# Staging of the parameter chunks: depth and order of the raw-weight buffer, and sharing of the low-part subtractions between VectorE and GpSimd

A Trainium2 kernel in raw Bass, reviewed for correctness before it was run.

## The reference

~~~python
import numpy as np
import jax
import jax.numpy as jnp
def _softmax(x, axis=-1):
    return jax.nn.softmax(x, axis=axis)
def _gelu(x):
    return jax.nn.gelu(x, approximate=True)
def _silu(x):
    return jax.nn.silu(x)
def _sigmoid(x):
    return jax.nn.sigmoid(x)
def _layernorm(x, axis=-1, eps=1e-05):
    m = jnp.mean(x, axis=axis, keepdims=True)
    v = jnp.var(x, axis=axis, keepdims=True)
    return (x - m) / jnp.sqrt(v + eps)
def _scatter_add(tgt, idx, src, axis=0):
    return tgt.at[idx].add(src)
def _segment_sum(src, seg, n):
    return jax.ops.segment_sum(src, seg, n)
kernel_name = 'mk_dlrm_tower_d1_rec_r8_8f5d8a'
def setup_inputs(seed: int=0):
    np.random.seed(seed)
    _w = jnp.asarray
    def _rec_inputs():
        import jax
        import jax.numpy as jnp
        _tk = jax.random.key(seed)
        dense_ctx = jax.random.normal(jax.random.fold_in(_tk, 190), (512, 16), jnp.float32)
        ids = jnp.stack([jax.random.randint(jax.random.fold_in(_tk, 200 + f), (512,), 0, v, jnp.int32) for f, v in enumerate([1000, 1250, 1250, 1250, 125000, 1000, 125000, 125000, 1000, 1250, 1000, 1000, 1000, 1250, 1250, 12500, 1250, 12500, 12500, 1000, 1000, 12500, 1250, 1000, 1250, 1000, 12500, 1000, 1250, 12500, 12500, 1250, 1250, 1000, 1000, 1000, 1250, 1250, 1000, 1250])], axis=1)
        tbl_0 = 0.05 * jax.random.normal(jax.random.fold_in(_tk, 500 + 0), (1000, 64), jnp.float32)
        tbl_1 = 0.05 * jax.random.normal(jax.random.fold_in(_tk, 500 + 1), (1250, 64), jnp.float32)
        tbl_2 = 0.05 * jax.random.normal(jax.random.fold_in(_tk, 500 + 2), (1250, 64), jnp.float32)
        tbl_3 = 0.05 * jax.random.normal(jax.random.fold_in(_tk, 500 + 3), (1250, 64), jnp.float32)
        tbl_4 = 0.05 * jax.random.normal(jax.random.fold_in(_tk, 500 + 4), (125000, 64), jnp.float32)
        tbl_5 = 0.05 * jax.random.normal(jax.random.fold_in(_tk, 500 + 5), (1000, 64), jnp.float32)
        tbl_6 = 0.05 * jax.random.normal(jax.random.fold_in(_tk, 500 + 6), (125000, 64), jnp.float32)
        tbl_7 = 0.05 * jax.random.normal(jax.random.fold_in(_tk, 500 + 7), (125000, 64), jnp.float32)
        tbl_8 = 0.05 * jax.random.normal(jax.random.fold_in(_tk, 500 + 8), (1000, 64), jnp.float32)
        tbl_9 = 0.05 * jax.random.normal(jax.random.fold_in(_tk, 500 + 9), (1250, 64), jnp.float32)
        tbl_10 = 0.05 * jax.random.normal(jax.random.fold_in(_tk, 500 + 10), (1000, 64), jnp.float32)
        tbl_11 = 0.05 * jax.random.normal(jax.random.fold_in(_tk, 500 + 11), (1000, 64), jnp.float32)
        tbl_12 = 0.05 * jax.random.normal(jax.random.fold_in(_tk, 500 + 12), (1000, 64), jnp.float32)
        tbl_13 = 0.05 * jax.random.normal(jax.random.fold_in(_tk, 500 + 13), (1250, 64), jnp.float32)
        tbl_14 = 0.05 * jax.random.normal(jax.random.fold_in(_tk, 500 + 14), (1250, 64), jnp.float32)
        tbl_15 = 0.05 * jax.random.normal(jax.random.fold_in(_tk, 500 + 15), (12500, 64), jnp.float32)
        tbl_16 = 0.05 * jax.random.normal(jax.random.fold_in(_tk, 500 + 16), (1250, 64), jnp.float32)
        tbl_17 = 0.05 * jax.random.normal(jax.random.fold_in(_tk, 500 + 17), (12500, 64), jnp.float32)
        tbl_18 = 0.05 * jax.random.normal(jax.random.fold_in(_tk, 500 + 18), (12500, 64), jnp.float32)
        tbl_19 = 0.05 * jax.random.normal(jax.random.fold_in(_tk, 500 + 19), (1000, 64), jnp.float32)
        tbl_20 = 0.05 * jax.random.normal(jax.random.fold_in(_tk, 500 + 20), (1000, 64), jnp.float32)
        tbl_21 = 0.05 * jax.random.normal(jax.random.fold_in(_tk, 500 + 21), (12500, 64), jnp.float32)
        tbl_22 = 0.05 * jax.random.normal(jax.random.fold_in(_tk, 500 + 22), (1250, 64), jnp.float32)
        tbl_23 = 0.05 * jax.random.normal(jax.random.fold_in(_tk, 500 + 23), (1000, 64), jnp.float32)
        tbl_24 = 0.05 * jax.random.normal(jax.random.fold_in(_tk, 500 + 24), (1250, 64), jnp.float32)
        tbl_25 = 0.05 * jax.random.normal(jax.random.fold_in(_tk, 500 + 25), (1000, 64), jnp.float32)
        tbl_26 = 0.05 * jax.random.normal(jax.random.fold_in(_tk, 500 + 26), (12500, 64), jnp.float32)
        tbl_27 = 0.05 * jax.random.normal(jax.random.fold_in(_tk, 500 + 27), (1000, 64), jnp.float32)
        tbl_28 = 0.05 * jax.random.normal(jax.random.fold_in(_tk, 500 + 28), (1250, 64), jnp.float32)
        tbl_29 = 0.05 * jax.random.normal(jax.random.fold_in(_tk, 500 + 29), (12500, 64), jnp.float32)
        tbl_30 = 0.05 * jax.random.normal(jax.random.fold_in(_tk, 500 + 30), (12500, 64), jnp.float32)
        tbl_31 = 0.05 * jax.random.normal(jax.random.fold_in(_tk, 500 + 31), (1250, 64), jnp.float32)
        tbl_32 = 0.05 * jax.random.normal(jax.random.fold_in(_tk, 500 + 32), (1250, 64), jnp.float32)
        tbl_33 = 0.05 * jax.random.normal(jax.random.fold_in(_tk, 500 + 33), (1000, 64), jnp.float32)
        tbl_34 = 0.05 * jax.random.normal(jax.random.fold_in(_tk, 500 + 34), (1000, 64), jnp.float32)
        tbl_35 = 0.05 * jax.random.normal(jax.random.fold_in(_tk, 500 + 35), (1000, 64), jnp.float32)
        tbl_36 = 0.05 * jax.random.normal(jax.random.fold_in(_tk, 500 + 36), (1250, 64), jnp.float32)
        tbl_37 = 0.05 * jax.random.normal(jax.random.fold_in(_tk, 500 + 37), (1250, 64), jnp.float32)
        tbl_38 = 0.05 * jax.random.normal(jax.random.fold_in(_tk, 500 + 38), (1000, 64), jnp.float32)
        tbl_39 = 0.05 * jax.random.normal(jax.random.fold_in(_tk, 500 + 39), (1250, 64), jnp.float32)
        _rk = jax.random.fold_in(_tk, 7)
        W_top1 = 0.0354441 * jax.random.normal(jax.random.fold_in(_tk, 801), (796, 512), jnp.float32)
        W_top2 = 0.0441942 * jax.random.normal(jax.random.fold_in(_tk, 802), (512, 256), jnp.float32)
        W_top3 = 0.0625 * jax.random.normal(jax.random.fold_in(_tk, 803), (256, 1), jnp.float32)
        b_top1 = jnp.zeros((512,), jnp.float32)
        b_top2 = jnp.zeros((256,), jnp.float32)
        return (dense_ctx, ids, tbl_0, tbl_1, tbl_2, tbl_3, tbl_4, tbl_5, tbl_6, tbl_7, tbl_8, tbl_9, tbl_10, tbl_11, tbl_12, tbl_13, tbl_14, tbl_15, tbl_16, tbl_17, tbl_18, tbl_19, tbl_20, tbl_21, tbl_22, tbl_23, tbl_24, tbl_25, tbl_26, tbl_27, tbl_28, tbl_29, tbl_30, tbl_31, tbl_32, tbl_33, tbl_34, tbl_35, tbl_36, tbl_37, tbl_38, tbl_39, W_top1, b_top1, W_top2, b_top2, W_top3)
    dense_ctx, ids, tbl_0, tbl_1, tbl_2, tbl_3, tbl_4, tbl_5, tbl_6, tbl_7, tbl_8, tbl_9, tbl_10, tbl_11, tbl_12, tbl_13, tbl_14, tbl_15, tbl_16, tbl_17, tbl_18, tbl_19, tbl_20, tbl_21, tbl_22, tbl_23, tbl_24, tbl_25, tbl_26, tbl_27, tbl_28, tbl_29, tbl_30, tbl_31, tbl_32, tbl_33, tbl_34, tbl_35, tbl_36, tbl_37, tbl_38, tbl_39, W_top1, b_top1, W_top2, b_top2, W_top3 = _rec_inputs()
    def _L0_rec_setup():
        import jax, jax.numpy as jnp
        import numpy as np
        B, N, E = (1024, 40, 64)
        P = N * (N - 1) // 2
        def _pair_indices(n):
            row, col = ([], [])
            for i in range(n - 1):
                for j in range(i + 1, n):
                    row.append(i)
                    col.append(j)
            return (np.asarray(row), np.asarray(col))
        key = jax.random.key(seed)
        k1, k2 = jax.random.split(key)
        inputs = jax.random.normal(k1, (B, N, E), dtype=jnp.float32)
        std = float(np.sqrt(2.0 / (E + E)))
        param = jax.random.normal(k2, (E, P, E), dtype=jnp.float32) * std
        return {'inputs': inputs, 'param': param}
    _L0_rec_all = _L0_rec_setup()
    _L0_rec_in = {k: v for k, v in _L0_rec_all.items() if k in ('param',)}
    del _L0_rec_all
    return {'dense_ctx': dense_ctx, 'ids': ids, 'tbl_0': tbl_0, 'tbl_1': tbl_1, 'tbl_2': tbl_2, 'tbl_3': tbl_3, 'tbl_4': tbl_4, 'tbl_5': tbl_5, 'tbl_6': tbl_6, 'tbl_7': tbl_7, 'tbl_8': tbl_8, 'tbl_9': tbl_9, 'tbl_10': tbl_10, 'tbl_11': tbl_11, 'tbl_12': tbl_12, 'tbl_13': tbl_13, 'tbl_14': tbl_14, 'tbl_15': tbl_15, 'tbl_16': tbl_16, 'tbl_17': tbl_17, 'tbl_18': tbl_18, 'tbl_19': tbl_19, 'tbl_20': tbl_20, 'tbl_21': tbl_21, 'tbl_22': tbl_22, 'tbl_23': tbl_23, 'tbl_24': tbl_24, 'tbl_25': tbl_25, 'tbl_26': tbl_26, 'tbl_27': tbl_27, 'tbl_28': tbl_28, 'tbl_29': tbl_29, 'tbl_30': tbl_30, 'tbl_31': tbl_31, 'tbl_32': tbl_32, 'tbl_33': tbl_33, 'tbl_34': tbl_34, 'tbl_35': tbl_35, 'tbl_36': tbl_36, 'tbl_37': tbl_37, 'tbl_38': tbl_38, 'tbl_39': tbl_39, 'W_top1': W_top1, 'b_top1': b_top1, 'W_top2': W_top2, 'b_top2': b_top2, 'W_top3': W_top3, 'L0_rec_param': _L0_rec_in['param']}
def reference(dense_ctx, ids, tbl_0, tbl_1, tbl_2, tbl_3, tbl_4, tbl_5, tbl_6, tbl_7, tbl_8, tbl_9, tbl_10, tbl_11, tbl_12, tbl_13, tbl_14, tbl_15, tbl_16, tbl_17, tbl_18, tbl_19, tbl_20, tbl_21, tbl_22, tbl_23, tbl_24, tbl_25, tbl_26, tbl_27, tbl_28, tbl_29, tbl_30, tbl_31, tbl_32, tbl_33, tbl_34, tbl_35, tbl_36, tbl_37, tbl_38, tbl_39, W_top1, b_top1, W_top2, b_top2, W_top3, L0_rec_param):
    import jax
    import jax.numpy as jnp
    def _L0_rec_ref(inputs, param):
        import jax, jax.numpy as jnp
        import numpy as np
        B, N, E = (1024, 40, 64)
        P = N * (N - 1) // 2
        def _pair_indices(n):
            row, col = ([], [])
            for i in range(n - 1):
                for j in range(i + 1, n):
                    row.append(i)
                    col.append(j)
            return (np.asarray(row), np.asarray(col))
        n = inputs.shape[1]
        rowidx, colidx = _pair_indices(n)
        p = inputs[:, rowidx]
        q = inputs[:, colidx]
        out = jnp.einsum('bie,fie,bif->bi', p, param, q)
        return out[:, None, :]
    e = jnp.stack([tbl_0[ids[:, 0]], tbl_1[ids[:, 1]], tbl_2[ids[:, 2]], tbl_3[ids[:, 3]], tbl_4[ids[:, 4]], tbl_5[ids[:, 5]], tbl_6[ids[:, 6]], tbl_7[ids[:, 7]], tbl_8[ids[:, 8]], tbl_9[ids[:, 9]], tbl_10[ids[:, 10]], tbl_11[ids[:, 11]], tbl_12[ids[:, 12]], tbl_13[ids[:, 13]], tbl_14[ids[:, 14]], tbl_15[ids[:, 15]], tbl_16[ids[:, 16]], tbl_17[ids[:, 17]], tbl_18[ids[:, 18]], tbl_19[ids[:, 19]], tbl_20[ids[:, 20]], tbl_21[ids[:, 21]], tbl_22[ids[:, 22]], tbl_23[ids[:, 23]], tbl_24[ids[:, 24]], tbl_25[ids[:, 25]], tbl_26[ids[:, 26]], tbl_27[ids[:, 27]], tbl_28[ids[:, 28]], tbl_29[ids[:, 29]], tbl_30[ids[:, 30]], tbl_31[ids[:, 31]], tbl_32[ids[:, 32]], tbl_33[ids[:, 33]], tbl_34[ids[:, 34]], tbl_35[ids[:, 35]], tbl_36[ids[:, 36]], tbl_37[ids[:, 37]], tbl_38[ids[:, 38]], tbl_39[ids[:, 39]]], axis=1)
    z = _L0_rec_ref(e, L0_rec_param)
    z = z.reshape(z.shape[0], -1)
    h = jnp.concatenate([z, dense_ctx], axis=1)
    h = jnp.maximum(h @ W_top1 + b_top1, 0.0)
    h = jnp.maximum(h @ W_top2 + b_top2, 0.0)
    y = h @ W_top3
    return y
_drawn_inputs = setup_inputs
def setup_inputs(seed=0):
    import zlib
    import numpy as np
    out = dict(_drawn_inputs(seed))
    spreads = {'b_top1': (0.0, 0.1), 'b_top2': (0.0, 0.1)}
    factors = {}
    for name, (base, spread) in spreads.items():
        noise = np.random.default_rng([zlib.crc32(name.encode()), seed]).standard_normal(out[name].shape)
        drawn = base * np.exp(spread * noise) if base else spread * noise
        out[name] = jnp.asarray(drawn.astype(out[name].dtype))
    for name, factor in factors.items():
        out[name] = (out[name] * factor).astype(out[name].dtype)
    return out
~~~

## The kernel before

This version passed the check below.

~~~python
from contextlib import ExitStack
import concourse.bass as bass
from concourse import mybir
P = 128
BATCH = 512
TABLES = 40
EMB = 64
DENSE = 16
HID1 = 512
HID2 = 256
BLOCKS = TABLES // 2
ROWBLKS = BATCH // P
QUAD = 32
F32 = mybir.dt.float32
F32R = mybir.dt.float32r
I32 = mybir.dt.int32
ALU = mybir.AluOpType
ACT = mybir.ActivationFunctionType
def plan_steps():
    steps, ends = [], []
    for m in range(BLOCKS):
        steps += [("cross", m, j) for j in range(m)]
        if m % 2:
            steps.append(("diag", m - 1, m))
        ends.append(len(steps))
    return steps, ends
def tile_pairs():
    tiles = []
    for kind, m, j in plan_steps()[0]:
        if kind == "cross":
            tiles += [((2 * j, c), (2 * j + 1, c)) for c in (2 * m, 2 * m + 1)]
        else:
            tiles += [((2 * k, 2 * k + 1), None) for k in (m, j)]
    return tiles
STEPS, BLOCK_END = plan_steps()
NSTEPS = len(STEPS)
CHUNK = 4
CHUNKS = NSTEPS // CHUNK
BATCH_STEPS = 4
ZTILES = 2 * P // QUAD * QUAD // 4
ZSTEPS = ZTILES // 2
ZCHUNKS = -(-NSTEPS // ZSTEPS)
DENSE_ROW = 8
def z_row(tile, odd):
    chunk, at = divmod(tile, ZTILES)
    return chunk * P + (at % 4) * QUAD + 2 * (at // 4) + odd
RAW_SLOTS = 2
W_SLOTS = 3
X_SLOTS = 3
V_SLOTS = 3
PROD_SLOTS = 8
BLOCK_LEAD = 10
POOL_FROM = 60
GATHERS_A_STEP = 2
ROW_SLOTS = 4
def block_prep_at():
    at = {0: [0, 1]}
    for m in range(1, BLOCKS - 1):
        at.setdefault(max(BLOCK_END[m - 1], BLOCK_END[m] - BLOCK_LEAD), []).append(m + 1)
    return at
def chunk_prep_at():
    at = {0: [0, 1]}
    for k in range(2, CHUNKS):
        at.setdefault(CHUNK * (k - 2) + 1, []).append(k)
    return at
def gather_after():
    ready = {m: t for t, v in block_prep_at().items() for m in v}
    free_at = [0 if m < ROW_SLOTS else ready[m - ROW_SLOTS] for m in range(BLOCKS)]
    queue = [(m, table, k) for m in range(BLOCKS) for table in range(2) for k in range(ROWBLKS)]
    first = [q for q in queue if free_at[q[0]] < POOL_FROM]
    queue = queue[len(first):]
    at = {POOL_FROM - 1: first}
    for t in range(POOL_FROM, NSTEPS):
        now = [q for q in queue[:GATHERS_A_STEP] if free_at[q[0]] < t]
        queue = queue[len(now):]
        at[t] = now
    assert not queue
    return at
def dlrm_tower(nc, dense_t, ids, tables, weights, w1, b1, w2, b2, w3, ident_in, out):
    assert NSTEPS % CHUNK == 0 and NSTEPS % BATCH_STEPS == 0
    prep_block, prep_chunk = block_prep_at(), chunk_prep_at()
    K1 = ZCHUNKS
    K2 = HID1 // P
    K3 = HID2 // P
    mlp_parts = [(1, k) for k in range(K1)] + [(2, k) for k in range(K2)]
    split_mlp_at = {2 * NSTEPS // 3 + 5 * i: part for i, part in enumerate(mlp_parts)}
    with ExitStack() as ctx:
        def sb(name, shape, dt):
            return ctx.enter_context(nc.sbuf_tensor(name, shape, dt))
        def sem(name):
            return ctx.enter_context(nc.semaphore(name))
        ident = sb("ident", [P, P + 2 * QUAD], F32)
        selector = sb("selector", [P, 2 * QUAD], F32)
        ids_sb = sb("ids_sb", [P, ROWBLKS, TABLES], I32)
        rows = sb("rows", [P, ROW_SLOTS, ROWBLKS, 2, EMB], F32)
        x_t = sb("x_t", [P, BLOCKS, BATCH], F32)
        x_split = sb("x_split", [P, 2, 2, BATCH], F32R)
        x_dup = sb("x_dup", [P, X_SLOTS, 2, 2, BATCH], F32R)
        raw = sb("raw", [P, RAW_SLOTS, CHUNK * P], F32)
        w_high = sb("w_high", [P, 2, CHUNK * P], F32R)
        w_low = sb("w_low", [P, 2, CHUNK * P], F32R)
        w_st = sb("w_st", [P, W_SLOTS, 2, CHUNK * P], F32R)
        prod = sb("prod", [P, PROD_SLOTS, 2, BATCH], F32)
        z_high = sb("z_high", [P, K1, BATCH], F32R)
        z_low = sb("z_low", [P, K1, BATCH], F32R)
        w3_sb = sb("w3_sb", [P, K3], F32)
        b1_sb = sb("b1_sb", [P, K2], F32)
        b2_sb = sb("b2_sb", [P, K3], F32)
        dense_sb = sb("dense_sb", [DENSE, BATCH], F32)
        w1_raw = sb("w1_raw", [P, HID1], F32)
        w1_high = sb("w1_high", [P, K1, HID1], F32R)
        w1_low = sb("w1_low", [P, K1, HID1], F32R)
        w2_raw = sb("w2_raw", [P, HID2], F32)
        w2_high = sb("w2_high", [P, K2, HID2], F32R)
        w2_low = sb("w2_low", [P, K2, HID2], F32R)
        h1 = prod[:, 0:2, :, :].rearrange("p a b n -> p (a b) n")
        h1_high = x_dup[:, 0, :, :, :].rearrange("p a b n -> p (a b) n")
        h1_low = x_dup[:, 1, :, :, :].rearrange("p a b n -> p (a b) n")
        h2 = prod[:, 4, :, :]
        y_sb = prod[0:1, 5, 0, :]
        v_ps = ctx.enter_context(nc.psum_tensor("v_ps", [P, V_SLOTS, 2, BATCH], F32))
        z_ps = ctx.enter_context(nc.psum_tensor("z_ps", [P, BATCH], F32))
        t_ps = ctx.enter_context(nc.psum_tensor("t_ps", [P, BATCH], F32))
        h1_ps = v_ps[:, 0:2, :, :].rearrange("p a b n -> p (a b) n")
        h2_ps = v_ps[:, 2, :, :]
        y_ps = t_ps[0:1, :]
        consts_loaded = sem("consts_loaded")
        ids_loaded = sem("ids_loaded")
        mlp_loaded = sem("mlp_loaded")
        w1_loaded = sem("w1_loaded")
        w2_loaded = sem("w2_loaded")
        gathered = [sem(f"gathered{m}") for m in range(BLOCKS)]
        transposed = sem("transposed")
        x_copied = sem("x_copied")
        x_low_done = sem("x_low_done")
        x_dup_moved = [sem(f"x_dup_moved{i}") for i in range(X_SLOTS)]
        raw_loaded = [sem(f"raw_loaded{i}") for i in range(RAW_SLOTS)]
        w_high_done = sem("w_high_done")
        w_st_high = sem("w_st_high")
        w_low_done = sem("w_low_done")
        w_low_moved = [sem(f"w_low_moved{i}") for i in range(W_SLOTS)]
        v_done = sem("v_done")
        prod_done = sem("prod_done")
        reduced = sem("reduced")
        z_high_done = sem("z_high_done")
        z_low_done = sem("z_low_done")
        w1_high_done = sem("w1_high_done")
        w1_low_done = sem("w1_low_done")
        w2_high_done = sem("w2_high_done")
        w2_low_done = sem("w2_low_done")
        h1_summed = sem("h1_summed")
        h1_done = sem("h1_done")
        h1_high_done = sem("h1_high_done")
        h1_low_done = sem("h1_low_done")
        h2_summed = sem("h2_summed")
        h2_done = sem("h2_done")
        y_summed = sem("y_summed")
        y_done = sem("y_done")
        y_stored = sem("y_stored")
        block = ctx.enter_context(nc.Block())
        def selector_at(tile):
            first = QUAD - 1 - 2 * (tile % ZTILES // 4)
            return selector[:, first:first + QUAD]
        def low_chunk(eng, k):
            eng.wait_ge(w_high_done, k + 1)
            if k >= 2:
                eng.wait_ge(w_low_moved[(k - 2) % W_SLOTS], 32 * ((k - 2) // W_SLOTS + 1))
            eng.tensor_tensor(w_low[:, k % 2, :], raw[:, k % RAW_SLOTS, :], w_high[:, k % 2, :],
                              ALU.subtract).then_inc(w_low_done, 1)
        def low_block(eng, m):
            eng.wait_ge(x_copied, 2 * (m + 1))
            if m >= 2:
                eng.wait_ge(x_dup_moved[(m - 2) % X_SLOTS], 64 * ((m - 2) // X_SLOTS + 1))
            eng.tensor_tensor(x_split[:, m % 2, 1, :], x_t[:, m, :], x_split[:, m % 2, 0, :],
                              ALU.subtract).then_inc(x_low_done, 1)
        @block.sync
        def _(sp):
            sp.dma_start(ids_sb[:, :, :], ids.rearrange("(k p) c -> p k c", p=P)).then_inc(ids_loaded, 16)
            sp.dma_start(ident[:, :], ident_in[:, 0:P + 2 * QUAD]).then_inc(consts_loaded, 16)
            sp.dma_start(selector[:, :], ident_in[:, P + 2 * QUAD:]).then_inc(consts_loaded, 16)
            sp.dma_start(dense_sb[:, :], dense_t).then_inc(consts_loaded, 16)
            def load_raw(k):
                if k >= RAW_SLOTS:
                    sp.wait_ge(w_high_done, k - RAW_SLOTS + 1)
                    sp.wait_ge(w_st_high, 2 * (k - RAW_SLOTS + 1))
                    sp.wait_ge(w_low_done, k - RAW_SLOTS + 1)
                sp.dma_start(raw[:, k % RAW_SLOTS, :], weights[:, k * CHUNK * P:(k + 1) * CHUNK * P]) \
                    .then_inc(raw_loaded[k % RAW_SLOTS], 16)
            def move_low(k):
                sp.wait_ge(w_low_done, k + 1)
                if k >= W_SLOTS:
                    sp.wait_ge(v_done, CHUNK * (k - W_SLOTS + 1))
                sp.dma_start(w_st[EMB:P, k % W_SLOTS, 0, :].bitcast(F32), w_low[0:EMB, k % 2, :].bitcast(F32)) \
                    .then_inc(w_low_moved[k % W_SLOTS], 16)
                sp.dma_start(w_st[0:EMB, k % W_SLOTS, 1, :].bitcast(F32), w_low[EMB:P, k % 2, :].bitcast(F32)) \
                    .then_inc(w_low_moved[k % W_SLOTS], 16)
            def duplicate(m):
                sp.wait_ge(x_copied, 2 * (m + 1))
                sp.wait_ge(x_low_done, m + 1)
                if m >= X_SLOTS:
                    sp.wait_ge(v_done, BLOCK_END[(m - X_SLOTS) | 1])
                for half in range(2):
                    for table in range(2):
                        sp.dma_start(x_dup[half * EMB:(half + 1) * EMB, m % X_SLOTS, table, :, :].bitcast(F32),
                                     x_split[table * EMB:(table + 1) * EMB, m % 2, :, :].bitcast(F32)) \
                            .then_inc(x_dup_moved[m % X_SLOTS], 16)
            for k in range(RAW_SLOTS):
                load_raw(k)
            for t in range(NSTEPS):
                for k in prep_chunk.get(t, []):
                    move_low(k)
                    if k + 1 >= RAW_SLOTS and k + 1 < CHUNKS:
                        load_raw(k + 1)
                for m in prep_block.get(t, []):
                    duplicate(m)
                layer, k = split_mlp_at.get(t + 4, (0, 0))
                if layer:
                    src, dst, loaded, low_done = ((w1, w1_raw, w1_loaded, w1_low_done) if layer == 1 else
                                                  (w2, w2_raw, w2_loaded, w2_low_done))
                    if k >= 1:
                        sp.wait_ge(low_done, k)
                    sp.dma_start(dst[:, :], src[k * P:(k + 1) * P, :]).then_inc(loaded, 16)
                if t == CHUNK:
                    sp.dma_start(b1_sb[:, :], b1).then_inc(mlp_loaded, 16)
                    sp.dma_start(b2_sb[:, :], b2).then_inc(mlp_loaded, 16)
                    sp.dma_start(w3_sb[:, :], w3).then_inc(mlp_loaded, 16)
            sp.wait_ge(y_done, 1)
            sp.dma_start(out, y_sb).then_inc(y_stored, 16)
            sp.wait_ge(y_stored, 16)
        @block.gpsimd
        def _(pool):
            def split_mlp_weights(part):
                layer, k = part
                sb_raw, high, low, high_done, low_done = (
                    (w1_raw, w1_high, w1_low, w1_high_done, w1_low_done) if layer == 1 else
                    (w2_raw, w2_high, w2_low, w2_high_done, w2_low_done))
                pool.wait_ge(high_done, k + 1)
                pool.tensor_tensor(low[:, k, :], sb_raw[:, :], high[:, k, :], ALU.subtract) \
                    .then_inc(low_done, 1)
            pool.wait_ge(ids_loaded, 16)
            for t, gathers in gather_after().items():
                if False:
                    for k in prep_chunk.get(t, []):
                        low_chunk(pool, k)
                    for m in prep_block.get(t, []):
                        low_block(pool, m)
                for m, table, k in gathers:
                    if m >= ROW_SLOTS and table == 0 and k == 0:
                        pool.wait_ge(transposed, m - ROW_SLOTS + 1)
                    c = 2 * m + table
                    pool.indirect_dma_start(
                        rows[:, m % ROW_SLOTS, k, table, :], None, tables[c],
                        bass.IndirectOffsetOnAxis(ap=ids_sb[:, k, c:c + 1], axis=0),
                    ).then_inc(gathered[m], 16)
                if t in split_mlp_at:
                    split_mlp_weights(split_mlp_at[t])
        @block.scalar
        def _(act):
            def split_chunk(k):
                act.wait_ge(raw_loaded[k % RAW_SLOTS], 16 * (k // RAW_SLOTS + 1))
                if k >= 2:
                    act.wait_ge(w_low_done, k - 1)
                nc.scalar.activation(w_high[:, k % 2, :], raw[:, k % RAW_SLOTS, :], ACT.Copy) \
                    .then_inc(w_high_done, 1)
                if k >= W_SLOTS:
                    act.wait_ge(v_done, CHUNK * (k - W_SLOTS + 1))
                for tile in range(2):
                    half = slice(tile * EMB, (tile + 1) * EMB)
                    nc.scalar.activation(w_st[half, k % W_SLOTS, tile, :], raw[half, k % RAW_SLOTS, :],
                                         ACT.Copy).then_inc(w_st_high, 1)
            def copy_block(m):
                act.wait_ge(transposed, m + 1)
                nc.scalar.activation(x_t[:, m, :], t_ps[:, :], ACT.Copy).then_inc(x_copied, 1)
                if m >= 2:
                    act.wait_ge(x_dup_moved[(m - 2) % X_SLOTS], 64 * ((m - 2) // X_SLOTS + 1))
                    act.wait_ge(x_low_done, m - 1)
                nc.scalar.activation(x_split[:, m % 2, 0, :], t_ps[:, :], ACT.Copy).then_inc(x_copied, 1)
            def z_chunk(n):
                act.wait_ge(reduced, min((n + 1) * ZSTEPS, NSTEPS) // BATCH_STEPS)
                nc.scalar.activation(z_high[:, n, :], z_ps[:, :], ACT.Copy).then_inc(z_high_done, 1)
            for t in range(NSTEPS):
                for k in prep_chunk.get(t, []):
                    split_chunk(k)
                for m in prep_block.get(t, []):
                    copy_block(m)
                if t >= ZSTEPS + 4 and (t - 4) % ZSTEPS == 0:
                    z_chunk((t - 4) // ZSTEPS - 1)
                layer, k = split_mlp_at.get(t, (0, 0))
                if layer == 1:
                    act.wait_ge(w1_loaded, 16 * (k + 1))
                    nc.scalar.activation(w1_high[:, k, :], w1_raw[:, :], ACT.Copy).then_inc(w1_high_done, 1)
                if layer == 2:
                    act.wait_ge(w2_loaded, 16 * (k + 1))
                    nc.scalar.activation(w2_high[:, k, :], w2_raw[:, :], ACT.Copy).then_inc(w2_high_done, 1)
            z_chunk(ZCHUNKS - 1)
            act.wait_ge(mlp_loaded, 48)
            for i in range(K2):
                act.wait_ge(h1_summed, i + 1)
                nc.scalar.activation(h1[:, i, :], h1_ps[:, i, :], ACT.Relu, bias=b1_sb[:, i:i + 1]) \
                    .then_inc(h1_done, 1)
                nc.scalar.activation(h1_high[:, i, :], h1_ps[:, i, :], ACT.Relu, bias=b1_sb[:, i:i + 1]) \
                    .then_inc(h1_high_done, 1)
            for i in range(K3):
                act.wait_ge(h2_summed, i + 1)
                nc.scalar.activation(h2[:, i, :], h2_ps[:, i, :], ACT.Relu, bias=b2_sb[:, i:i + 1]) \
                    .then_inc(h2_done, 1)
            act.wait_ge(y_summed, 1)
            nc.scalar.activation(y_sb, y_ps, ACT.Copy).then_inc(y_done, 1)
        @block.vector
        def _(dve):
            def z_chunk(n):
                dve.wait_ge(z_high_done, n + 1)
                nc.vector.tensor_tensor(z_low[:, n, :], z_ps[:, :], z_high[:, n, :], ALU.subtract) \
                    .then_inc(z_low_done, 1)
            def multiply(t):
                kind, m, j = STEPS[t]
                dve.wait_ge(v_done, t + 1)
                if t >= PROD_SLOTS:
                    dve.wait_ge(reduced, (t - PROD_SLOTS) // BATCH_STEPS + 1)
                if kind == "cross":
                    x = x_t[:, j, :].unsqueeze(1).to_broadcast([P, 2, BATCH])
                else:
                    x = x_t[:, m:m + 2, :]
                nc.vector.tensor_tensor(prod[:, t % PROD_SLOTS, :, :], v_ps[:, t % V_SLOTS, :, :], x,
                                        ALU.mult).then_inc(prod_done, 1)
            for t in range(NSTEPS):
                if True:
                    for k in prep_chunk.get(t, []):
                        low_chunk(dve, k)
                    for m in prep_block.get(t, []):
                        low_block(dve, m)
                if t >= ZSTEPS + 4 and (t - 4) % ZSTEPS == 0:
                    z_chunk((t - 4) // ZSTEPS - 1)
                multiply(t)
            z_chunk(ZCHUNKS - 1)
            for i in range(K2):
                dve.wait_ge(h1_done, i + 1)
                dve.wait_ge(h1_high_done, i + 1)
                nc.vector.tensor_tensor(h1_low[:, i, :], h1[:, i, :], h1_high[:, i, :], ALU.subtract) \
                    .then_inc(h1_low_done, 1)
        @block.tensor
        def _(pe):
            def transpose_block(m):
                pe.wait_ge(gathered[m], 16 * 2 * ROWBLKS)
                if m >= 1:
                    pe.wait_ge(x_copied, 2 * m)
                for k in range(ROWBLKS):
                    last = nc.tensor.transpose(
                        t_ps[:, k * P:(k + 1) * P],
                        rows[:, m % ROW_SLOTS, k, :, :].rearrange("p c e -> p (c e)"),
                        ident[:, QUAD:QUAD + P])
                last.then_inc(transposed, 1)
            def bilinear(t):
                kind, m, j = STEPS[t]
                k, at = divmod(t, CHUNK)
                if at == 0:
                    pe.wait_ge(w_st_high, 2 * (k + 1))
                    pe.wait_ge(w_low_moved[k % W_SLOTS], 32 * (k // W_SLOTS + 1))
                newest = max(m, j)
                pe.wait_ge(x_dup_moved[newest % X_SLOTS], 64 * (newest // X_SLOTS + 1))
                if t >= V_SLOTS:
                    pe.wait_ge(prod_done, t - V_SLOTS + 1)
                for tile in range(2):
                    blk, table = (m, tile) if kind == "cross" else ((m, j)[tile], 1)
                    for part in range(2):
                        last = nc.tensor.matmul(
                            v_ps[:, t % V_SLOTS, tile, :],
                            w_st[:, k % W_SLOTS, tile, at * P:(at + 1) * P],
                            x_dup[:, blk % X_SLOTS, table, part, :],
                            start=(part == 0), stop=(part == 1))
                last.then_inc(v_done, 1)
            def reduce_batch(n):
                t0 = n * BATCH_STEPS
                chunk = t0 // ZSTEPS
                pe.wait_ge(prod_done, t0 + BATCH_STEPS)
                if t0 % ZSTEPS == 0 and chunk >= 1:
                    pe.wait_ge(z_high_done, chunk)
                    pe.wait_ge(z_low_done, chunk)
                tiles = min(ZTILES, 2 * NSTEPS - chunk * ZTILES)
                for i in range(2 * BATCH_STEPS):
                    step, tile = t0 + i // 2, 2 * t0 + i
                    quad = tile % 4
                    at = tile % ZTILES
                    dense_follows = quad == 0 and chunk == ZCHUNKS - 1
                    last = nc.tensor.matmul(z_ps[quad * QUAD:(quad + 1) * QUAD, :], selector_at(tile),
                                            prod[:, step % PROD_SLOTS, i % 2, :],
                                            start=(at < 4), stop=(at >= tiles - 4 and not dense_follows))
                if t0 == NSTEPS - BATCH_STEPS:
                    last = nc.tensor.matmul(z_ps[0:QUAD, :],
                                            ident[0:DENSE, QUAD - DENSE_ROW:2 * QUAD - DENSE_ROW],
                                            dense_sb[:, :], start=False, stop=True)
                last.then_inc(reduced, 1)
            pe.wait_ge(consts_loaded, 48)
            for t in range(NSTEPS):
                for m in prep_block.get(t, []):
                    transpose_block(m)
                bilinear(t)
                if t >= V_SLOTS and (t - V_SLOTS) % BATCH_STEPS == BATCH_STEPS - 1:
                    reduce_batch((t - V_SLOTS) // BATCH_STEPS)
            for n in range((NSTEPS - 1 - V_SLOTS - BATCH_STEPS + 1) // BATCH_STEPS + 1, NSTEPS // BATCH_STEPS):
                reduce_batch(n)
            def layer(out_ps, w_hi, w_lo, in_hi, in_lo, chunks, in_ready, summed):
                for n in range(chunks):
                    if in_ready is not None:
                        in_ready(n)
                    for p, (w, x) in enumerate(((w_hi, in_hi), (w_lo, in_hi), (w_hi, in_lo))):
                        last = nc.tensor.matmul(out_ps, w(n), x(n), start=(n == 0 and p == 0),
                                                stop=(n == chunks - 1 and p == 2))
                last.then_inc(summed, 1)
            pe.wait_ge(prod_done, NSTEPS)
            pe.wait_ge(w1_high_done, K1)
            pe.wait_ge(w1_low_done, K1)
            def z_ready(n):
                pe.wait_ge(z_high_done, n + 1)
                pe.wait_ge(z_low_done, n + 1)
            def h1_ready(n):
                pe.wait_ge(h1_high_done, n + 1)
                pe.wait_ge(h1_low_done, n + 1)
            for i in range(K2):
                cols = slice(i * P, (i + 1) * P)
                layer(h1_ps[:, i, :], lambda n: w1_high[:, n, cols], lambda n: w1_low[:, n, cols],
                      lambda n: z_high[:, n, :], lambda n: z_low[:, n, :], K1, z_ready if i == 0 else None,
                      h1_summed)
            pe.wait_ge(w2_high_done, K2)
            pe.wait_ge(w2_low_done, K2)
            for i in range(K3):
                cols = slice(i * P, (i + 1) * P)
                layer(h2_ps[:, i, :], lambda n: w2_high[:, n, cols], lambda n: w2_low[:, n, cols],
                      lambda n: h1_high[:, n, :], lambda n: h1_low[:, n, :], K2, h1_ready if i == 0 else None,
                      h2_summed)
            pe.wait_ge(mlp_loaded, 48)
            pe.wait_ge(x_copied, 2 * BLOCKS)
            for n in range(K3):
                pe.wait_ge(h2_done, n + 1)
                last = nc.tensor.matmul(y_ps, w3_sb[:, n:n + 1], h2[:, n, :], start=(n == 0),
                                        stop=(n == K3 - 1))
            last.then_inc(y_summed, 1)
def kernel(**inputs):
    import numpy as np
    import concourse.bacc as bacc
    from concourse.bass_utils import run_bass_kernel_spmd
    pair_of = {}
    for r in range(TABLES - 1):
        for c in range(r + 1, TABLES):
            pair_of[(r, c)] = len(pair_of)
    tiles = tile_pairs()
    param = np.asarray(inputs["L0_rec_param"])
    npairs = param.shape[1]
    order = np.array([[npairs if rc is None else pair_of[rc] for rc in t] for t in tiles])
    padded = np.concatenate([param, np.zeros((EMB, 1, EMB), param.dtype)], axis=1)
    weights = padded[:, order.reshape(NSTEPS, 2, 2), :]
    weights = np.ascontiguousarray(weights.transpose(2, 0, 1, 3, 4).reshape(P, NSTEPS * P))
    w_top1 = np.asarray(inputs["W_top1"])
    w1 = np.zeros((ZCHUNKS * P, HID1), w_top1.dtype)
    for t, pairs in enumerate(tiles):
        for odd, rc in enumerate(pairs):
            if rc is not None:
                w1[z_row(t, odd)] = w_top1[pair_of[rc]]
    dense_at = (ZCHUNKS - 1) * P + DENSE_ROW
    w1[dense_at:dense_at + DENSE] = w_top1[npairs:]
    consts = np.zeros((P, P + 4 * QUAD), np.float32)
    consts[:, QUAD:QUAD + P] = np.eye(P, dtype=np.float32)
    consts[0:EMB, P + 2 * QUAD + QUAD - 1] = 1.0
    consts[EMB:P, P + 2 * QUAD + QUAD] = 1.0
    arrays = {
        "dense_t": np.ascontiguousarray(np.asarray(inputs["dense_ctx"]).T),
        "ids": np.ascontiguousarray(inputs["ids"]),
        "weights": weights,
        "w1": w1,
        "b1": np.ascontiguousarray(np.asarray(inputs["b_top1"]).reshape(-1, P).T),
        "w2": np.ascontiguousarray(inputs["W_top2"]),
        "b2": np.ascontiguousarray(np.asarray(inputs["b_top2"]).reshape(-1, P).T),
        "w3": np.ascontiguousarray(np.asarray(inputs["W_top3"]).reshape(-1, P).T),
        "consts": consts,
    }
    for c in range(TABLES):
        arrays[f"tbl_{c}"] = np.ascontiguousarray(inputs[f"tbl_{c}"])
    nc = bacc.Bacc("TRN2", target_bir_lowering=False, num_devices=1)
    dram = {name: nc.dram_tensor(name, a.shape, mybir.dt.from_np(a.dtype), kind="ExternalInput").ap()
            for name, a in arrays.items()}
    y = nc.dram_tensor("y", (1, BATCH), F32, kind="ExternalOutput").ap()
    dlrm_tower(nc, dram["dense_t"], dram["ids"], [dram[f"tbl_{c}"] for c in range(TABLES)], dram["weights"],
               dram["w1"], dram["b1"], dram["w2"], dram["b2"], dram["w3"], dram["consts"], y)
    result = run_bass_kernel_spmd(nc, [arrays], core_ids=[0])
    return result.results[0]["y"].reshape(BATCH, 1)
~~~

## The change

The change takes work off VectorE, which multiplies every bilinear result in `v_ps`. From step 60 on, GpSimd computes the float32r low parts of the weight chunks and embedding blocks. The raw-weight buffer grows from two slots to three. The load two chunks ahead is issued before the current low part is moved, so ScalarE finds its next chunk already in SBUF.

~~~diff
--- before.py
+++ after.py
@@ -43,9 +43,9 @@
 DENSE_ROW = 8
 def z_row(tile, odd):
     chunk, at = divmod(tile, ZTILES)
     return chunk * P + (at % 4) * QUAD + 2 * (at // 4) + odd
-RAW_SLOTS = 2
+RAW_SLOTS = 3
 W_SLOTS = 3
 X_SLOTS = 3
 V_SLOTS = 3
 PROD_SLOTS = 8
@@ -207,11 +207,11 @@
             for k in range(RAW_SLOTS):
                 load_raw(k)
             for t in range(NSTEPS):
                 for k in prep_chunk.get(t, []):
+                    if RAW_SLOTS <= k + RAW_SLOTS - 1 < CHUNKS:
+                        load_raw(k + RAW_SLOTS - 1)
                     move_low(k)
-                    if k + 1 >= RAW_SLOTS and k + 1 < CHUNKS:
-                        load_raw(k + 1)
                 for m in prep_block.get(t, []):
                     duplicate(m)
                 layer, k = split_mlp_at.get(t + 4, (0, 0))
                 if layer:
@@ -238,9 +238,9 @@
                 pool.tensor_tensor(low[:, k, :], sb_raw[:, :], high[:, k, :], ALU.subtract) \
                     .then_inc(low_done, 1)
             pool.wait_ge(ids_loaded, 16)
             for t, gathers in gather_after().items():
-                if False:
+                if t >= POOL_FROM:
                     for k in prep_chunk.get(t, []):
                         low_chunk(pool, k)
                     for m in prep_block.get(t, []):
                         low_block(pool, m)
@@ -323,9 +323,9 @@
                     x = x_t[:, m:m + 2, :]
                 nc.vector.tensor_tensor(prod[:, t % PROD_SLOTS, :, :], v_ps[:, t % V_SLOTS, :, :], x,
                                         ALU.mult).then_inc(prod_done, 1)
             for t in range(NSTEPS):
-                if True:
+                if t < POOL_FROM:
                     for k in prep_chunk.get(t, []):
                         low_chunk(dve, k)
                     for m in prep_block.get(t, []):
                         low_block(dve, m)
~~~

## The check

The check is the build for the chip, then a run in the instruction-level simulator with its race detector on. The run must end, and the outputs must be finite and agree with the reference within bounds. The ways it can end:

A. it passes
B. a data race: two accesses to the same memory (SBUF, PSUM or DRAM) that nothing orders, a PSUM bank conflict among them
C. a semaphore race: a wait that different increments can meet, or an increment or clear that is not ordered with a wait and can change what the wait sees
D. deadlock or hang: instructions wait on each other for ever, whether the build finds the cycle, the simulator stops, or the run times out
E. NaN or inf turns up in an output or on the way
F. wrong values: finite, but they differ from the reference by more than the check allows
G. a read of memory that was never written or still holds another tile's data, or an access out of bounds
H. the build refuses the kernel: no space, an operand or instruction that the hardware rules do not allow, or a check of the builder such as low-precision accumulation
I. the chip stops the program with an error

## The review, before the run

**Schedule.** `plan_steps` gives 190 cross and 10 diagonal steps, so NSTEPS is 200 and CHUNKS is 50. ZTILES is 64, ZSTEPS 32 and ZCHUNKS 7. Chunk k ≥ 2 is prepared at t = 4k−7. VectorE therefore keeps chunks 0–16 (t = 57) and blocks 0–11 (t = 50). GpSimd takes chunks 17–49 (from t = 61) and blocks 12–19 (from t = 62). `gather_after()` has keys 59 to 199 without a gap, so no preparation is skipped or done twice.

**SBUF space.** All tensors stay allocated until the ExitStack closes. Bytes per partition:
- ident 768, selector 256, ids 640, rows 8192: 9856.
- x_t 40960, x_split 8192, x_dup 24576: running total 83584.
- raw at three slots 6144, w_high and w_low 8192, w_st 12288: 110208.
- prod 32768, z_high and z_low 28672, w3/b1/b2 32: 171680.
- dense_sb 2048 (its 16 rows still reserve the bytes on every partition), w1_raw 2048, w1_high and w1_low 28672: 204448.
- w2_raw 1024, w2_high and w2_low 8192: 213664.

The Trainium skill's page "SBUF — State Buffer" gives 224 KiB active per partition on trn2, less 16 KiB of DMA-descriptor scratch. That leaves about 208 KiB, or 212992 bytes. With `RAW_SLOTS = 2` the kernel needed 211616 and fitted with 1376 to spare. `RAW_SLOTS = 3` adds 2048 and ends 672 bytes over. The h1, h2 and y tensors are views of prod and x_dup, so they neither add to the sum nor offer anything to recover. This place deserves the least trust, and it would be met while the kernel is built.

**`w_low_done` at the handover.** The semaphore now has two producers. GpSimd's `low_chunk(17)` waits for `w_high_done` ≥ 18 and for chunk 15 to be moved.
- ScalarE's high part of chunk 17 needs raw 17 and `w_low_done` ≥ 16, which only covers chunk 15.
- Earlier in ScalarE's order, chunk 16's w_st copies need `v_done` ≥ 56. That implies only 53 products.
- VectorE does low 16 after `multiply(56)`, so nothing orders low 16 before low 17.

The old SP order hid this: `load_raw(17)` came after `move_low(16)`, which waits for 17 increments. Now `load_raw(k + RAW_SLOTS - 1)` issues raw 17 before `move_low(15)`. `move_low(16)`, waiting for 17, can be met by GpSimd's chunk 17 and then read `w_low[:, 0, :]` before VectorE has written it. This is a real semaphore race with a data race behind it, reached only if the build succeeds.

**Block handover: safe.** `low_block(12)` follows `copy_block(12)`, which follows the transpose placed after `bilinear(61)`. That step waits for 59 products, by which time VectorE's `low_block(11)` is done.

**Raw slot reuse.** `load_raw(k)` waits for the high copy, both w_st copies and the low part of chunk k−3. The counts are right for three slots apart from the handover. The load positions cover chunks 3 to 49 once each, after the first three.

**Deadlock: none found.** GpSimd's gathers for blocks up to 15 need only `transposed` ≥ 12. Gathers 16–19 start at t = 63, 75, 89 and 103, after the transposes that free their row slots. The MLP splits run from t = 133 and wait on earlier SP and ScalarE work.

**PSUM and rules.** v_ps, z_ps and t_ps fill all 16 KiB as before. The moved subtractions touch only SBUF, so GpSimd's lack of PSUM access does not matter. The operand dtypes match the subtractions GpSimd already performs in `split_mlp_weights`.

**Numerics.** The arithmetic and layouts are unchanged.

Chances: A 3%, B 7%, C 17%, D 1%, E 1%, F 1%, G 1%, H 68%, I 1%.
Forecast: H

## The result

The version was refused by the build.

~~~text
AssertionError: ran out of SBUF while allocating tensor w2_low (dt.float32r[128, 4, 256]); need 4096B, have 3200B (base=226144, top=229344)
  line 482, in kernel: dlrm_tower(nc, dram["dense_t"], dram["ids"], [dram[f"tbl_{c}"] for c in range(TABLES)], dram["weights"],
  line 115, in dlrm_tower: w2_low = sb("w2_low", [P, K2, HID2], F32R)
  line 89, in sb: return ctx.enter_context(nc.sbuf_tensor(name, shape, dt))
~~~

## The repair

A later version passed the same check. Against the failing version:

~~~diff
--- before.py
+++ after.py
@@ -110,7 +110,7 @@
         w1_raw = sb("w1_raw", [P, HID1], F32)
         w1_high = sb("w1_high", [P, K1, HID1], F32R)
         w1_low = sb("w1_low", [P, K1, HID1], F32R)
-        w2_raw = sb("w2_raw", [P, HID2], F32)
+        w2_raw = w1_raw[:, 0:HID2]
         w2_high = sb("w2_high", [P, K2, HID2], F32R)
         w2_low = sb("w2_low", [P, K2, HID2], F32R)
         h1 = prod[:, 0:2, :, :].rearrange("p a b n -> p (a b) n")
@@ -219,6 +219,8 @@
                                                   (w2, w2_raw, w2_loaded, w2_low_done))
                     if k >= 1:
                         sp.wait_ge(low_done, k)
+                    elif layer == 2:
+                        sp.wait_ge(w1_low_done, K1)
                     sp.dma_start(dst[:, :], src[k * P:(k + 1) * P, :]).then_inc(loaded, 16)
                 if t == CHUNK:
                     sp.dma_start(b1_sb[:, :], b1).then_inc(mlp_loaded, 16)
@@ -239,7 +241,7 @@
                     .then_inc(low_done, 1)
             pool.wait_ge(ids_loaded, 16)
             for t, gathers in gather_after().items():
-                if t >= POOL_FROM:
+                if False:
                     for k in prep_chunk.get(t, []):
                         low_chunk(pool, k)
                     for m in prep_block.get(t, []):
@@ -324,7 +326,7 @@
                 nc.vector.tensor_tensor(prod[:, t % PROD_SLOTS, :, :], v_ps[:, t % V_SLOTS, :, :], x,
                                         ALU.mult).then_inc(prod_done, 1)
             for t in range(NSTEPS):
-                if t < POOL_FROM:
+                if True:
                     for k in prep_chunk.get(t, []):
                         low_chunk(dve, k)
                     for m in prep_block.get(t, []):
~~~

## Which parts matter

Each of these was run through the same check:

- only the part of the repair at lines 113 to 113 (from `w2_raw = sb("w2_raw", [P, HID2], F32)`) of the failing version: failed with a semaphore race ("SemaphoreRace: SP (I-269) waits for semaphore $136 w_low_done >= 17, which can be met by DVE (I-1948) (incremented it to 17) and also by Pool (I-1008) (incremented it to 18): on hardware the wait may pass after either.")
- the repair without its part at lines 222 to 222 (from `sp.dma_start(dst[:, :], src[k * P:(k + 1) * P, :]).then_inc(loaded, 16`) of the failing version: failed with a data race ("RaceCondition: Single-core race (core 0) / WRITE(w1_raw) without proper synchronization with prior op READ(w1_raw) which is Pool instruction #172, but this WRITE is only synchronized with Pool instructions through #171. The current op is SDMA packets on HWDGE queue of SP (qSPDynamicHW) engines 0,1,2,3,4,5,6,7,8,9,10,11,12,13,14,15 (#221 on engine 0). / Prior Instruction I-1119 :  PL TensorTensor wait:S[w1_high_done]>=7 out=[dt.float32r@w1_low_set+3072:[[3584, 128], [1, 512]]] in=[dt.float32@w1_raw_set:[[512, 128], [1, 512]], dt.float32r@w1_high_set+3072:")
- the repair without its part at lines 242 to 242 (from `if t >= POOL_FROM:`) of the failing version: failed with a semaphore race ("SemaphoreRace: SP (I-269) waits for semaphore $136 w_low_done >= 17, which can be met by DVE (I-1949) (incremented it to 17) and also by Pool (I-1009) (incremented it to 18): on hardware the wait may pass after either.")
- the repair without its part at lines 327 to 327 (from `if t < POOL_FROM:`) of the failing version: deadlocked ("DeadlockException: Deadlock detected! / simulate(): machine quiescent with 8 timeline(s) still parked — deadlock: /   core 0 I-1034: parked on SemWait { wait: SyncWait { sync_type: semaphore, id: 125, ant_name: Some("transposed"), wait_mode: sem_ge_imm, wait_value: Some(14), wait_reg: None }, receive_overhead_ns: 8 }")
- only the part of the repair at lines 222 to 222 (from `sp.dma_start(dst[:, :], src[k * P:(k + 1) * P, :]).then_inc(loaded, 16`) of the failing version: was refused by the build, as before
- only the part of the repair at lines 242 to 242 (from `if t >= POOL_FROM:`) of the failing version: was refused by the build, as before

## Why

**The fault.** `RAW_SLOTS = 3` makes `raw = sb("raw", [P, RAW_SLOTS, CHUNK * P], F32)` 3 × 512 × 4 = 6144 bytes per partition, where two slots took 4096. All tensors are entered into one `ExitStack`, so none is released before the end, and the list before the change already nearly filled SBUF.

The tool refuses `w2_low`, the last SBUF tensor: it needs 4 × 256 × 4 = 4096 bytes, and 229344 − 226144 = 3200 are left, so it is 896 short. With two slots the base would be 2048 lower, leaving 5248 bytes and 1152 to spare after `w2_low`. The extra slot therefore accounts for the whole shortage. The line named in the message is only where the space ran out.

The shapes before `w2_low` add up to 209568 bytes, while the base is 226144. The difference is 16576, which is 16 KiB plus 192; the top is 32 below 224 KiB. The evidence does not show what takes these 192 and 32 bytes.

**What removes the refusal.** `w2_raw = w1_raw[:, 0:HID2]` drops a separate tensor of 256 × 4 = 1024 bytes. The base becomes 225120, 4224 bytes are left, and `w2_low` fits with 128 to spare. The run with only this line got past the build and failed later, so this line cures the refusal. The parts at lines 222 and 242, each run alone, were refused as before.

**What the alias needs.** The first w2 load now overwrites the buffer that the last w1 split reads. `sp.wait_ge(w1_low_done, K1)` orders the two. Without it the run shows a write to `w1_raw` against a Pool read. That read's output lies at `w1_low_set+3072`, and 3072 / 512 = 6, the last of the seven w1 chunks. The new wait is a real ordering.

**The second fault, behind the refusal.** With only the alias, the run ends in a semaphore race on `w_low_done >= 17`. VectorE makes the low parts of chunks 0 to 16, the last at t = 57. GpSimd starts with chunk 17 at t = 61. Both increment `w_low_done`, and GpSimd's chunk 17 waits for ScalarE's high part and the move of chunk 15, not for VectorE's chunk 16.

Two SP waits ask for 17: `move_low(16)` and, later, `load_raw(19)`. The message does not name the trip. Either increment can satisfy the count, so `move_low(16)` could copy a slot whose chunk 16 is not yet written.

`if False` on GpSimd and `if True` on VectorE leave one producer. They cure the race by giving up the division of work; they have nothing to do with space. They need each other:
- Without the line 242 part both engines subtract, and the same wait races.
- Without the line 327 part nobody makes chunk 17. SP stands at `move_low(17)` (t = 61), waiting for `w_low_done` ≥ 18. PE stands at step 68, waiting for that move. `transpose_block(13)` comes later in PE's code, at t = 74, so `transposed` stops at 13. By count the waiter for 14 is GpSimd's gather for block 17, because ScalarE is already held at `split_chunk(19)` (t = 69).

The two-producer division with a separate semaphore for each engine was not run. Nor was a return to two slots with the rest of the change kept.

## On a chip

The refused program never reaches a chip, but the limit is no whim of the builder: `w2_low` would end at 226144 + 4096 = 230240, past the 229376 bytes that the Trainium skill's page "SBUF — State Buffer" gives as active per partition; nothing shown says what an access there does. The semaphore race behind it would matter on hardware, since the tool says the wait may pass after either increment and the code then copies `w_low`.

## The review in hindsight

The forecast was right. The deciding step was adding every `sb(...)` shape, including the rows reserved by `dense_sb`, and setting the total against 224 KiB less 16 KiB.

Two figures were off. The review put the kernel "672 bytes over", taking the usable space to be exactly 212992 bytes; the tool shows 896. The 224-byte difference is the 192 bytes below the base and the 32 at the top that the shapes do not explain. Its figure of "1376 to spare" for two slots is likewise 1152 by the tool's numbers. With a narrower shortage the same assumption could have turned the verdict.

The review also found the fault behind the refusal: two producers of `w_low_done` at chunk 17, and a wait for 17 that either can meet. The run with only the alias reports a semaphore race on that count. The data race it placed behind that one is not shown by any run.

## What to carry to other kernels

When a buffer gains a slot, add up all allocations per partition that are alive together before looking at the schedule, and leave, beyond the 16 KiB of DMA-descriptor scratch, a few hundred bytes for what the shapes do not show. When the space is won back by letting two buffers share memory, order the first write of the new user after every read and write of the old one. When work behind a counting semaphore is split between two engines, check at the handover that no wait can be met by the second engine's increment before the first engine's last one.
